# A change to a kernel

A Trainium2 kernel in raw Bass. Each change is traced through the code before it is run; then its result is given, and at the end why.

## The inputs

The reference program's inputs, by name, type and shape:

~~~text
L0_attn_x: float32 [8, 256, 128]
L0_attn_in_w: float32 [256, 128]
L0_attn_in_b: float32 [256]
L0_attn_conv_w: float32 [256, 1, 4]
L0_attn_conv_b: float32 [256]
L0_attn_xp_w: float32 [32, 256]
L0_attn_xp_b: float32 [32]
L0_attn_out_w: float32 [128, 16]
L0_attn_out_b: float32 [128]
L0_ffn_w1_w: float32 [512, 128]
L0_ffn_w1_s: float32 [512]
L0_ffn_w2_w: float32 [512, 128]
L0_ffn_w2_s: float32 [512]
L0_ffn_h1_w: float32 [512, 512]
L0_ffn_h1_s: float32 [512]
L0_ffn_h2_w: float32 [512, 512]
L0_ffn_h2_s: float32 [512]
L0_ffn_w3_w: float32 [128, 512]
L0_ffn_w3_s: float32 [128]
L1_attn_wq: float32 [128, 1024]
L1_attn_wk: float32 [128, 1024]
L1_attn_wv: float32 [128, 1024]
L1_attn_wo: float32 [1024, 128]
L1_attn_W1: float32 [16, 64, 64]
L1_attn_b1: float32 [16, 1, 64]
L1_attn_theta: float32 [16, 64, 1]
L1_attn_theta_bias: float32 [16, 1, 1]
L1_attn_alpha: float32 [64]
L1_attn_gamma: float32 [16, 1, 64]
L1_attn_beta: float32 [16, 1, 64]
L1_ffn_gate_w: float32 [8, 128]
L1_ffn_gate_b: float32 [8]
L1_ffn_w1: float32 [8, 128, 512]
L1_ffn_b1: float32 [8, 512]
L1_ffn_w2: float32 [8, 512, 128]
L1_ffn_b2: float32 [8, 128]
L1_ffn_sw1: float32 [128, 512]
L1_ffn_sb1: float32 [512]
L1_ffn_sw2: float32 [512, 128]
L1_ffn_sb2: float32 [128]
~~~

## The kernel

This version passes the check below. Parts that the changes do not touch are left out, as marked.

~~~python
from contextlib import ExitStack
import concourse.bass as bass
from concourse import mybir
F32 = mybir.dt.float32
F32R = mybir.dt.float32r
U32 = mybir.dt.uint32
ALU = mybir.AluOpType
ACT = mybir.ActivationFunctionType
AX_X = mybir.AxisListType.X
P = 128
BATCH, SEQ, D = 8, 256, 128
TOK = BATCH * SEQ
NB = 512
NBLK = TOK // NB
BPB = NB // SEQ
# ... lines 16 to 20 left out
NH, HD, CH = 16, 64, 64
NCH = SEQ // CH
NQ = NH // 2
QD = NQ * HD
EXP = 8
# ... lines 26 to 40 left out
M_CENTER, M_MEAN, M_NEG, M_IDENT = range(4)
class Signal:
    def __init__(self, sem, per):
        self.sem, self.per = sem, per
    def at(self, i, k):
        return i * self.per + (k + self.per)
    def before(self, i, k):
        return i * self.per + k
def build(nc, a, out):
    with ExitStack() as ctx:
        def sb(name, shape, dt=F32):
            return ctx.enter_context(nc.sbuf_tensor(name, shape, dt))
        def sem(name):
            return ctx.enter_context(nc.semaphore(name))
# ... lines 55 to 61 left out
        mats = sb("mats", [P, 4 * P])
        cols = sb("cols", [P, NCOLS])
        def mat(n):
            return mats[:, n * P:(n + 1) * P]
# ... lines 66 to 76 left out
        xb_s = sb("xb_s", [P, 2, NB], F32R)
        shift = sb("shift", [HALF + 1, NH * HD], F32R)
        both = sb("both", [HALF + 1, P], F32R)
# ... lines 80 to 83 left out
        xgT = sb("xgT", [P, 2, NB])
# ... lines 85 to 95 left out
        e_init = sb("e_init", [P, NH * HD])
# ... lines 97 to 104 left out
        hpad = cut(DC * BPB * (PAD + SEQ)).rearrange("p (c b s) -> p c b s", c=DC, b=BPB)
        conv = cut(DC * NB).rearrange("p (c n) -> p c n", c=DC)
        hs = cut(DC * NB).rearrange("p (c n) -> p c n", c=DC)
        u0 = cut(KC * NB).rearrange("p (c n) -> p c n", c=KC)
        g1 = cut(KC * NB).rearrange("p (c n) -> p c n", c=KC)
        g2 = u0
        ssm = cut(5 * NB).rearrange("p (c n) -> p c n", c=5)
        res = cut(NB)
        used[0] = DC * BPB * (PAD + SEQ)
        used[0] = 0
        xkT = cut(NQ * NB).rearrange("p (q n) -> p q n", q=NQ)
        xqT = cut(NQ * NB).rearrange("p (q n) -> p q n", q=NQ)
        hid = cut(KC * NB).rearrange("p (f n) -> p f n", f=KC)
        hidt = cut(2 * KC * P).rearrange("p (b f t) -> p b f t", b=2, f=KC)
        eta_all = cut(NT * NH)
        combT = l0[0:EXP, 5 * NH * HD:5 * NH * HD + NB]
        xh, gx, eg, esum, ktok = (l0[:, n * NH * HD:(n + 1) * NH * HD] for n in range(5))
# ... lines 122 to 124 left out
        wst = sb("wst", [P, BPB, QD])
# ... lines 126 to 135 left out
        lsq = got[:, 1].rearrange("p k d -> p (k d)")[:, 0:NB]
# ... lines 137 to 151 left out
        rows, steps, ends, tiles, bases = (acc[:, 1536 + n:1536 + n + w] for n, w in (
            (0, 4 * QUADS), (64, NT), (80, EXP), (88, EXP), (96, EXP)))
# ... lines 154 to 157 left out
        ps = ctx.enter_context(nc.psum_tensor("ps", [P, 8 * NB], F32))
        def bank(n, rows=P, a0=0):
            return ps[a0:a0 + rows, n * NB:(n + 1) * NB]
# ... lines 161 to 175 left out
        a_pad = signal("a_pad", DC)
        a_conv = signal("a_conv", DC)
        a_hs = signal("a_hs", DC)
        a_w12 = signal("a_w12", KC)
        a_silu = signal("a_silu", KC)
        a_u = signal("a_u", KC)
        a_h1 = signal("a_h1", KC)
        a_g1 = signal("a_g1", KC)
        a_h2 = signal("a_h2", KC)
        a_g2 = signal("a_g2", KC)
        a_xp = signal("a_xp", 1)
        a_ex = signal("a_ex", 5)
        a_b = signal("a_b", 2)
        a_y = signal("a_y", BPB)
        a_o = signal("a_o", 1)
        a_w3 = signal("a_w3", 1)
        a_res = signal("a_res", 2)
        a_step = sem("a_step")
        p_dve, p_pe, p_pool = sem("p_dve"), sem("p_pe"), sem("p_pool")
        b_gate, b_gz, b_th, b_idx, b_comb, b_ct, b_ctc = (
            sem(n) for n in ("b_gate", "b_gz", "b_th", "b_idx", "b_comb", "b_ct", "b_ctc"))
        b_eta, c_st = sem("b_eta"), sem("c_st")
        b_xs = signal("b_xs", 2)
        x_st = [sem("x_st" + str(i)) for i in range(NBLK)]
        x_ld = sem("x_ld")
        b_cld = signal("b_cld", 16)
        b_mask, b_rank, b_pos, b_tile, b_bias = (sem(n) for n in ("b_mask", "b_rank", "b_pos", "b_tile", "b_bias"))
        zeroed, z_st = sem("zeroed"), sem("z_st")
        x_sc, g_ld = sem("x_sc"), [sem("g_ld" + str(b)) for b in range(NBLK)]
        xg_ld, w_ld, y_st = ([sem(n + str(m)) for m in range(k)] for n, k in (("xg_ld", 2), ("w_ld", 3), ("y_st", 2)))
        g_sc, f_pe, f_res = (sem(n) for n in ("g_sc", "f_pe", "f_res"))
        r_pe, r_act, r_dve = sem("r_pe"), sem("r_act"), sem("r_dve")
        z_pe = signal("z_pe", 2 * NCH)
        z_sq = signal("z_sq", 2 * NCH)
        z_ve = signal("z_ve", 2 * NCH)
        z_r = signal("z_r", 2 * NCH)
        z_xh = signal("z_xh", 2 * NCH)
        z_eg = signal("z_eg", 2 * NCH)
        z_es = signal("z_es", 2 * NCH)
        q_pe = signal("q_pe", 2 * NCH)
        q_sq = signal("q_sq", 2 * NCH)
        q_ve = signal("q_ve", 2 * NCH)
        q_r = signal("q_r", 2 * NCH)
        q_n = signal("q_n", 2 * NCH)
        t_out = signal("t_out", 1)
        t_res = signal("t_res", 1)
        t_dma = sem("t_dma")
        b_step = sem("b_step")
        norms = [(0, 0), (0, 1), (0, 2), (1, 0), (0, 3), (1, 1), (1, 2), (1, 3)]
        norm_no = {k: n for n, k in enumerate(norms)}
        def next_norms(i):
            if i == NBLK - 1:
                return [(1, i - 1)]
            return [(0, i + 1)] + ([(1, i - 1)] if i else [])
        slots = []
        def take_slot(key, s, v):
            slots.append((key, s, v))
        def slot_norm(key):
            take_slot(("norm",) + key, ln_rb, norm_no[key] + 1)
        slot_norm((0, 0))
        for i in range(NBLK):
            for m in range(DC):
                take_slot(("in", i, m), a_pad.sem, a_pad.at(i, m + 1))
            for m in range(KC):
                take_slot(("w1", i, m), a_silu.sem, a_silu.at(i, m + 1))
                take_slot(("w2", i, m), a_u.sem, a_u.at(i, m + 1))
            for m in range(KC):
                take_slot(("h1", i, m), a_g1.sem, a_g1.at(i, m + 1))
            slot_norm(next_norms(i)[0])
            for m in range(KC):
                take_slot(("h2", i, m), a_g2.sem, a_g2.at(i, m + 1))
            if i == NBLK - 1:
                take_slot(("gate", 0, 0), b_gz, 1)
            if len(next_norms(i)) == 2:
                slot_norm(next_norms(i)[1])
            take_slot(("xp", i, 0), a_ex.sem, a_ex.at(i, 4))
            take_slot(("w3", i, 0), a_res.sem, a_res.at(i, 1))
            take_slot(("out", i, 0), a_res.sem, a_res.at(i, 2))
            if i == 0:
                take_slot(("prep", 0, 0), p_dve, 3)
        slot_no = {k: n for n, (k, _, _) in enumerate(slots)}
        last_slot = {n % 7: (s, v) for n, (_, s, v) in enumerate(slots)}
        def slot_bank(*key):
            return bank(2) if key == ("norm", 1, NBLK - 1) else bank(slot_no[key] % 7)
        RING0 = 4
        ring = []
        def ring_pair(kind, i, c, who):
            ring.extend(((kind, i, (c, p)), who) for p in range(2))
        def ring_each(kind, i, who):
            ring.extend(((kind, i, q), who) for q in range(NQ))
        def ring_shared(i):
            ring.extend((("su", i, f), r_act) for f in range(KC))
        TILES = 4 * QUADS
        STEPS = {(0, 3): 5, (1, 0): 5, (1, 1): 2, (1, 2): 6, (1, 3): 5,
# ... lines 270 to 290 left out
        for i in range(NBLK):
            ring_pair("kt", i, 0, r_act)
            if i:
                ring_pair("v", i - 1, 2, r_act)
            ring_tiles(steps_of(i, 0, 0, 3))
            ring_pair("t", i, 1, r_act)
            if i == 0:
                ring_shared(0)
            ring_tiles(steps_of(i, 0, 3, 9))
            ring_pair("w", i, 0, r_dve)
            ring_pair("kt", i, 1, r_act)
            if i:
                ring_pair("v", i - 1, 3, r_act)
            ring_tiles(steps_of(i, 1, 0, 1))
            ring_each("q", i, r_act)
            ring_tiles(steps_of(i, 1, 1, 9))
            ring_pair("t", i, 2, r_act)
            ring_pair("w", i, 1, r_dve)
            ring_pair("kt", i, 2, r_act)
            if i:
                ring_shared(i)
            ring_tiles(steps_of(i, 2, 0, 1))
            ring_pair("v", i, 0, r_act)
            ring_tiles(steps_of(i, 2, 1, 4))
            ring_pair("t", i, 3, r_act)
            ring_tiles(steps_of(i, 2, 4, 9))
            ring_pair("w", i, 2, r_dve)
            ring_pair("kt", i, 3, r_act)
            ring_pair("v", i, 1, r_act)
            ring_tiles(steps_of(i, 3, 0, 3))
            if i + 1 < NBLK:
                ring_each("k", i + 1, r_act)
                ring_tiles(steps_of(i, 3, 3, 4))
                ring_pair("t", i + 1, 0, r_act)
            ring_tiles(steps_of(i, 3, 4, 9))
            ring_pair("w", i, 3, r_dve)
        ring_pair("v", NBLK - 1, 2, r_act)
        ring_pair("v", NBLK - 1, 3, r_act)
        ring_no = {k: n for n, (k, _) in enumerate(ring)}
        taken_no = {}
        for s in (r_act, r_dve):
            taken_no.update({k: n + 1 for n, k in enumerate(k for k, who in ring if who is s)})
        bank7 = [("out", 0), ("out", 1), ("out", 2), ("fin", 0), ("fin", 1), ("fin", 2), ("out", 3)]
        def ring_bank(key):
# ... lines 335 to 340 stand in the diff
            return t.rearrange("p (c b k) -> p b c k", b=BPB, c=NCH)
        def over_d(t):
            return t.unsqueeze(2).to_broadcast([P, NQ, HD])
        def qd(t):
            return t.rearrange("p (q d) -> p q d", q=NQ)
        def blk(i):
            return bass.ds(i * NB, NB)
        block = ctx.enter_context(nc.Block())
        @block.sync
        def _(sp):
            for s in credited:
                sp.sem_inc(s.sem, s.per)
            sp.dma_start(mats[:, :], a["mats"]).then_inc(ld_x, 16)
            sp.dma_start(x_sb[:, blk(0)], a["xT"][:, blk(0)]).then_inc(ld_x, 16)
            sp.dma_start(in_w, a["in_w"]).then_inc(ld_a, 16)
            sp.dma_start(cols[:, :], a["cols"]).then_inc(ld_small, 16)
            sp.dma_start(w1[:, :], a["w1"]).then_inc(ld_a, 16)
            sp.dma_start(w2[:, :], a["w2"]).then_inc(ld_a, 16)
            for i in range(1, NBLK):
                sp.dma_start(x_sb[:, blk(i)], a["xT"][:, blk(i)]).then_inc(ld_xr, 16)
            sp.dma_start(xp_w[:, :, :], a["xp_w"]).then_inc(ld_a, 16)
            sp.dma_start(xp_b, a["xp_b"]).then_inc(ld_a, 16)
            sp.dma_start(ones, a["ones"]).then_inc(ld_a, 16)
            sp.dma_start(out_w, a["out_w"]).then_inc(ld_a, 16)
            sp.dma_start(h1[:, :, :], a["h1"]).then_inc(ld_b, 16)
            sp.dma_start(h2[:, :, :], a["h2"]).then_inc(ld_b, 16)
            sp.dma_start(w3[:, :, :], a["w3"]).then_inc(ld_b, 16)
            for dst, name in ((wq_f, "wq"), (wk_f, "wk"), (wv_f, "wv"), (mb2[:, :], "mb2"),
                              (gate_w, "gate_w"), (w_init[:, :], "w_init")):
                sp.dma_start(dst, a[name]).then_inc(ld_c, 16)
            sp.dma_start(e_init[:, :], a["e_init"]).then_inc(ld_c, 16)
            sp.dma_start(wo[:, :, :], a["wo"]).then_inc(ld_c, 16)
            sp.dma_start(gg[:, :], a["gamma_row"].partition_broadcast(P)).then_inc(ld_c, 16)
            sp.dma_start(gb[:, :], a["beta_row"].partition_broadcast(P)).then_inc(ld_c, 16)
            sp.dma_start(wqT, a["wqT"]).then_inc(ld_c, 16)
            sp.dma_start(wkT, a["wkT"]).then_inc(ld_c, 16)
            sp.dma_start(sw2[:, :, :], a["mw2"][:, EXP * KC:, :]).then_inc(ld_m, 16)
            sp.dma_start(sw1_f, a["mw1"][:, EXP, :]).then_inc(ld_s, 16)
            sp.wait_ge(zeroed, 1)
            sp.dma_start(xs_dram.rearrange("(t p) d -> p t d", p=P),
                         zeros.unsqueeze(1).to_broadcast([P, SLOTS // P, D])).then_inc(z_st, 16)
            for i in range(NBLK):
                sp.wait_ge(a_res.sem, a_res.at(i, 2))
                sp.dma_start(x_dram[:, blk(i)], x_sb[:, blk(i)]).then_inc(x_st[i], 16)
# ... lines 385 to 428 left out
            for i in range(NBLK):
# ... lines 430 to 433 left out
                sp.dma_start(out[:, i * NB:(i + 1) * NB], acc[:, i * NB:(i + 1) * NB]).then_inc(t_dma, 16)
            sp.wait_ge(t_dma, NBLK * 16)
        @block.gpsimd
        def _(pool):
# ... lines 438 to 479 left out
            def split_tokens(i):
                pool.tensor_copy(xb_s[:, 0], xn[:, i * NB:(i + 1) * NB]).then_inc(b_xs.sem, 1)
                pool.wait_ge(b_xs.sem, b_xs.at(i, 1))
                pool.tensor_tensor(xb_s[:, 1], xn[:, i * NB:(i + 1) * NB], xb_s[:, 0],
# ... lines 484 to 537 left out
        def _(pe):
# ... lines 539 to 544 left out
            def centre(turn, i):
# ... lines 546 to 554 left out
                pe.matmul(bank(7), mat(M_CENTER), x_sb[:, blk(i)], start=True, stop=True).then_inc(ln_centred, 1)
            def squares_mean(turn, i):
# ... lines 557 to 562 left out
                for j in range(NB // P):
                    mm = pe.matmul(to[:, j:j + 1], lsq[:, j * P:(j + 1) * P], mats[:, M_MEAN * P:M_MEAN * P + 1],
                                   start=True, stop=True)
                mm.then_inc(ln_var, 1)
            def spread_over(turn, i):
                pe.wait_ge(ln_dg, norm_no[turn, i] + 1)
                pe.matmul(slot_bank("norm", turn, i), mat(M_MEAN), lsq, start=True, stop=True).then_inc(ln_bc, 1)
# ... lines 570 to 588 left out
            for i in range(NBLK):
# ... lines 590 to 604 left out
                for k in range(KC):
                    pe.wait_ge(a_u.sem, a_u.at(i, k + 1))
                    for m in range(KC):
                        mm = pe.matmul(to[m], h1[:, k, m * P:(m + 1) * P], u0[:, k],
                                       start=(k == 0), stop=(k == KC - 1), skip_group_check=True)
# ... lines 610 to 615 left out
                for k in range(KC):
                    pe.wait_ge(a_g1.sem, a_g1.at(i, k + 1))
                    for m in range(KC):
                        mm = pe.matmul(to[m], h2[:, k, m * P:(m + 1) * P], g1[:, k],
                                       start=(k == 0), stop=(k == KC - 1), skip_group_check=True)
# ... lines 621 to 643 left out
                pe.wait_ge(a_y.sem, a_y.at(i, BPB))
# ... lines 645 to 649 left out
            def free(kind, i, which):
# ... lines 651 to 656 left out
                return bank(ring_bank((kind, i, which)))
# ... lines 658 to 670 left out
            def project_targets(i, c):
                for p in range(2):
                    to = free("t", i, (c, p))
                    product(to, lambda s: xb_s[:, s, c * P:(c + 1) * P], lambda s: by_parity(wt[:, s], p), False)
                    pe.matmul(to, both[:, :], by_parity(shift, p), start=False, stop=True).then_inc(r_pe, 1)
            def turn(kind, i, c, pair):
                for s in range(2):
                    to = free(kind, i, (c, s))
                    for n in range(4):
                        mm = pe.transpose(to[:, n * P:(n + 1) * P], pair(4 * s + n), mat(M_IDENT))
# ... lines 681 to 683 left out
            def turn_queries(i, c):
                pe.wait_ge(q_n.sem, q_n.at(i, 2 * c + 2))
                turn("v", i, c, lambda q: sq2[:, q * P:(q + 1) * P])
            def shared_up(i):
                for f in range(KC):
                    product(free("su", i, f), lambda s: sw1[:, s, f * P:(f + 1) * P],
                            lambda s: xb_s[:, s]).then_inc(r_pe, 1)
            def slots_turned(n):
                pe.wait_ge(xg_ld[n % 2], 16 * (n // 2 + 1))
                to = free("qt", n, 0)
                for t in range(4):
                    mm = pe.transpose(to[:, t * P:(t + 1) * P], xg[:, n % 2, t], mat(M_IDENT))
                mm.then_inc(r_pe, 1)
            def tile_up(k):
                n, t = divmod(k, 4)
                pe.wait_ge(r_act, taken_no["qt", n, 0])
                pe.wait_ge(w_ld[k % 3], 32 * (k // 3 + 1))
                to = free("mu", k, 0)
                for f in range(KC):
                    mm = pe.matmul(to[:, f * P:(f + 1) * P], wtile[:, k % 3, 0, f * P:(f + 1) * P],
                                   xgT[:, n % 2, t * P:(t + 1) * P], start=True, stop=True)
                mm.then_inc(r_pe, 1)
            def tile_down(k):
                pe.wait_ge(r_act, taken_no["mu", k, 0])
                to = free("y", k, 0)
                for f in range(KC):
                    mm = pe.matmul(to[:, 0:P], hidt[:, k % 2, f], wtile[:, k % 3, 1, f * P:(f + 1) * P],
                                   start=(f == 0), stop=(f == KC - 1))
                mm.then_inc(r_pe, 1)
            def tiles(steps):
                for k in steps:
                    if k == 0:
                        slots_turned(0)
                    if k >= 2:
                        tile_down(k - 2)
                    if (k + 1) % 4 == 0 and k + 1 < TILES:
                        slots_turned((k + 1) // 4)
                    if k < TILES:
                        tile_up(k)
            def bank7_free(kind, n):
                at = bank7.index((kind, n))
                if at:
                    who, k = bank7[at - 1]
                    if who == "out":
                        pe.wait_ge(t_res.sem, t_res.at(k, 1))
                    else:
                        pe.wait_ge(f_res, k + 1)
            def through(to, x, w, i, c, done, first):
                if not first:
                    pe.wait_ge(r_dve, taken_no["w", i, (c if done is q_pe else c - 1, 1)])
                for p in range(2):
                    for q in range(NQ):
                        for b in range(BPB):
                            r = slice(64 * p, 64 * p + 64)
                            at = (to + p) * NB + q * HD
                            fr = c * P + b * CH
# ... lines 740 to 752 stand in the diff
                else:
                    pe.wait_ge(r_act, taken_no["k", i, NQ - 1])
                    through(0, xkT, lambda r, b, q: w_init[r, q * HD:(q + 1) * HD], i, c, z_pe, True)
            def queries_through(i, c):
                pe.wait_ge(q_n.sem, q_n.at(i, 2 * c) if c else q_n.before(i, 2 * NCH))
# ... lines 758 to 766 stand in the diff
                to = [free("w", i, (c, b)) for b in range(BPB)]
                pe.wait_ge(z_eg.sem, z_eg.at(i, 2 * c + 2))
                for b in range(BPB):
                    for q in range(NQ):
                        for p in range(2):
                            r = slice(64 * b, 64 * b + 64)
                            nat = slice((2 * q + p) * HD, (2 * q + p + 1) * HD)
                            mm = pe.matmul(to[b][64 * p:64 * p + 64, q * HD:(q + 1) * HD],
                                           ktok[r, nat], eg[r, nat], start=True, stop=True,
                                           skip_group_check=True)
                    mm.then_inc(r_pe, 1)
            def project_out(i):
                bank7_free("out", i)
                pe.wait_ge(b_cld.sem, b_cld.at(i, 16))
                pe.wait_ge(r_act, taken_no["su", i, KC - 1])
                pe.wait_ge(ld_m, 16)
                pe.matmul(bank(7), wqo[:, :], xn[:, i * NB:(i + 1) * NB], start=True, stop=False, skip_group_check=True)
                pe.matmul(bank(7), mb2[:, :], combT[:, :], start=False, stop=False, skip_group_check=True)
                for f in range(KC):
                    pe.matmul(bank(7), sw2[:, f], hid[:, f], start=False, stop=False, skip_group_check=True)
            def project_rest(i, a, z):
                pe.wait_ge(r_act, taken_no["v", i, (z - 1, 1)])
                for q in range(NQ):
                    mm = pe.matmul(bank(7)[:, a * P:z * P], wo[:, q], xqT[:, q, a * P:z * P], start=False,
                                   stop=(q == NQ - 1),
                                   skip_group_check=True)
                if z == NCH:
                    mm.then_inc(t_out.sem, 1)
            def routed_rows(b, first):
                pe.wait_ge(g_sc, b + 1)
                for k in range(8):
                    mm = pe.matmul(bank(7)[:, k // 2 * P:(k // 2 + 1) * P], got[:, b, k], mat(M_IDENT),
                                   start=(first and k % 2 == 0), stop=(first and k % 2 == 1), skip_group_check=not first)
                return mm
            def routed_out(b):
                bank7_free("fin", b)
                routed_rows(b, True).then_inc(f_pe, 1)
            def tokens_turned(g):
                to = free("x", 0, g)
                for n in range(4):
                    mm = pe.transpose(to[:, n * P:(n + 1) * P], xn[:, (4 * g + n) * P:(4 * g + n + 1) * P],
                                      mat(M_IDENT))
                mm.then_inc(r_pe, 1)
            def ranks():
                pe.wait_ge(b_comb, 1)
                pe.transpose(bank(3)[:, 3 * P:4 * P], comb_all, mat(M_IDENT)).then_inc(b_ct, 1)
                pe.wait_ge(b_mask, 1)
                pe.matmul(bank(2)[:, 0:P], lower, mask, start=True, stop=False)
                pe.matmul(bank(2)[:, 0:P], all_ones, ahead, start=False, stop=True)
                pe.matmul(bank(2)[:, P:P + EXP], all_ones, within.rearrange("p (e j) -> p e j", e=EXP)[:, :, NT - 1],
                          start=True, stop=True).then_inc(b_rank, 1)
            project_keys(0, 0, 3)
            centre(1, NBLK - 1)
            project_keys(0, 3, NQ)
            squares_mean(1, NBLK - 1)
            for g in range(3):
                tokens_turned(g)
            project_targets(0, 0)
            spread_over(1, NBLK - 1)
            pe.wait_ge(ln_out.sem, ln_out.at(norm_no[1, NBLK - 1], 1))
            pe.wait_ge(*last_slot[3])
            gates(bank(3), NT - NCH, NT)
# ... lines 829 to 840 stand in the diff
                if i:
                    turn_queries(i - 1, 2)
                tiles(steps_of(i, 0, 0, 1))
                if i:
                    queries_through(i - 1, NCH - 1)
                tiles(steps_of(i, 0, 1, 3))
                project_targets(i, 1)
                if i == 0:
                    shared_up(0)
                    ranks()
                tiles(steps_of(i, 0, 3, 9))
                if i:
                    project_out(i - 1)
                to_next(i, 0)
                turn_keys(i, 1)
                if i:
                    turn_queries(i - 1, 3)
                tiles(steps_of(i, 1, 0, 1))
                if i:
                    project_rest(i - 1, 0, NCH)
                project_queries(i)
                tiles(steps_of(i, 1, 1, 9))
                queries_through(i, 0)
                project_targets(i, 2)
                to_next(i, 1)
                turn_keys(i, 2)
                if i:
                    shared_up(i)
                tiles(steps_of(i, 2, 0, 1))
                turn_queries(i, 0)
                queries_through(i, 1)
                tiles(steps_of(i, 2, 1, 4))
                if i == NBLK - 1:
                    routed_out(0)
                project_targets(i, 3)
                tiles(steps_of(i, 2, 4, 9))
                to_next(i, 2)
                turn_keys(i, 3)
                turn_queries(i, 1)
                tiles(steps_of(i, 3, 0, 1))
                queries_through(i, 2)
                tiles(steps_of(i, 3, 1, 3))
                if i == NBLK - 1:
                    routed_out(1)
                if i + 1 < NBLK:
# ... lines 886 to 893 stand in the diff
            turn_queries(NBLK - 1, 2)
            queries_through(NBLK - 1, 3)
            routed_out(2)
            project_out(NBLK - 1)
            routed_rows(NBLK - 1, False)
            project_rest(NBLK - 1, 0, 3)
            turn_queries(NBLK - 1, 3)
            project_rest(NBLK - 1, 3, NCH)
        @block.scalar
        def _(act):
            def squared(turn, i):
                n = norm_no[turn, i]
                act.wait_ge(ln_centred, n + 1)
                act.activation(lsq, bank(7), ACT.Square).then_inc(ln_sq, 1)
            def spread_in(turn, i):
                n = norm_no[turn, i]
                act.wait_ge(ln_bc, n + 1)
                act.activation(lsq, slot_bank("norm", turn, i), ACT.Copy).then_inc(ln_rb, 1)
            def gates_in(n, a, z):
                act.wait_ge(b_gz, n)
                act.activation(route[:, a:z], route[:, a:z], ACT.Tanh, scale=0.5).then_inc(b_th, 1)
            act.wait_ge(eps_set, 6)
            act.activation(small[:, 100:102], eps_ln, ACT.Square)
            squared(0, 0)
            spread_in(0, 0)
            act.wait_ge(ld_small, 16)
            act.wait_ge(pads_set, 1)
            for i in range(NBLK):
                ahead_of = next_norms(i)
                for m in range(DC):
                    act.wait_ge(a_in.sem, a_in.at(i, m + 1))
                    act.wait_ge(a_conv.sem, a_conv.before(i, m + 1))
                    act.activation(hpad[:, m, :, PAD:PAD + SEQ],
                                   slot_bank("in", i, m).rearrange("p (b s) -> p b s", b=BPB),
                                   ACT.Identity, bias=col("in_b", m)).then_inc(a_pad.sem, 1)
                for m in range(KC):
                    act.wait_ge(a_w12.sem, a_w12.at(i, m + 1))
                    if m == 0:
                        act.wait_ge(a_w3.sem, a_w3.before(i, 1))
                    act.activation(u0[:, m], slot_bank("w1", i, m), ACT.Silu,
                                   scale=col("w1_s", m)).then_inc(a_silu.sem, 1)
                squared(*ahead_of[0])
                for m in range(KC):
                    act.wait_ge(a_h1.sem, a_h1.at(i, m + 1))
# ... lines 938 to 940 left out
                for m in range(DC):
                    act.wait_ge(a_conv.sem, a_conv.at(i, m + 1))
                    act.activation(hs[:, m], conv[:, m], ACT.Silu, bias=col("conv_b", m)).then_inc(a_hs.sem, 1)
# ... lines 944 to 952 left out
                act.wait_ge(a_y.sem, a_y.before(i, BPB))
# ... lines 954 to 963 left out
            def take(kind, i, which):
                act.wait_ge(r_pe, ring_no[kind, i, which] + 1)
                return bank(ring_bank((kind, i, which)))
# ... lines 967 to 988 left out
            def key_squares(i, c):
                for p in range(2):
                    act.wait_ge(z_pe.sem, z_pe.at(i, 2 * c + p + 1))
                    act.wait_ge(z_eg.sem, z_eg.at(i, 2 * c) if c else z_eg.before(i, 2 * NCH))
                    act.activation(sq[:, p * QD:(p + 1) * QD], bank(p), ACT.Square).then_inc(z_sq.sem, 1)
            def query_squares(i, c):
                for p in range(2):
                    act.wait_ge(q_pe.sem, q_pe.at(i, 2 * c + p + 1))
                    act.activation(sq2[:, p * QD:(p + 1) * QD], bank(2 + p), ACT.Square)\
                        .then_inc(q_sq.sem, 1)
            def shared_gelus(i):
                act.wait_ge(t_out.sem, t_out.before(i, 1))
                for f in range(KC):
                    act.activation(hid[:, f], take("su", i, f), ACT.Gelu,
                                   bias=col("b1", EXP * KC + f)).then_inc(r_act, 1)
# ... lines 1004 to 1008 left out
            def tile_gelus(k):
# ... lines 1010 to 1014 left out
                for f in range(KC):
                    ins = act.activation(hidt[:, k % 2, f], src[:, f * P:(f + 1) * P], ACT.Gelu,
                                         bias=b1t[:, k * KC + f:k * KC + f + 1])
# ... lines 1018 to 1119 left out
        def _(dve):
            tt, ts, stt = dve.tensor_tensor, dve.tensor_scalar, dve.scalar_tensor_tensor
            def deviations(turn, i):
                dve.wait_ge(ln_var, norm_no[turn, i] + 1)
                ts(dev[:, 0:4], slot_bank("norm", turn, i)[:, 0:4], LN_EPS, None, ALU.add).then_inc(ln_sd, 1)
            def diagonals(turn, i):
                dve.wait_ge(ln_rs, norm_no[turn, i] + 1)
                for j in range(NB // P):
                    ins = ts(lsq[:, j * P:(j + 1) * P], mat(M_IDENT), dev[:, j:j + 1], float(P), ALU.mult, ALU.mult)
                ins.then_inc(ln_dg, 1)
            def normalised(turn, i):
                dve.wait_ge(ln_rb, norm_no[turn, i] + 1)
                o = xn[:, blk(i)]
                if turn:
                    tt(by_chunk(o), by_batch(bank(7)), by_batch(lsq), ALU.mult).then_inc(ln_out.sem, 1)
                else:
                    tt(o, bank(7), lsq, ALU.mult).then_inc(ln_out.sem, 1)
# ... lines 1137 to 1149 left out
            def scaled_weights():
# ... lines 1151 to 1153 left out
                step(stt(be_wo[:, :], col("sb2"), 0.1, be_wo[:, :], ALU.mult, ALU.add))
# ... lines 1155 to 1157 left out
                step(dve.tensor_tensor_scan(lower, all_ones, mat(M_IDENT), 0.0, ALU.mult, ALU.add))
                step(tt(lower, lower, mat(M_IDENT), ALU.subtract))
                step(dve.tensor_tensor_scan(rows, all_ones[:, 0:4 * QUADS], all_ones[:, 0:4 * QUADS], 0.0,
                                            ALU.mult, ALU.add))
                step(ts(steps, rows[:, 0:NT], 1.0, float(P), ALU.subtract, ALU.mult))
            def centred_states():
                step(dve.tensor_reduce(pstat[:, 0:NQ], qd(w_init[:, :]), AX_X, ALU.add))
                step(ts(pstat[:, 0:NQ], pstat[:, 0:NQ], 1.0 / HD, None, ALU.mult))
                step(tt(qd(w_init[:, :]), qd(w_init[:, :]), over_d(pstat[:, 0:NQ]), ALU.subtract))
                e3 = e_init[:, :].rearrange("p (h d) -> p h d", d=HD)
                step(dve.tensor_reduce(pstat[:, 0:NH], e3, AX_X, ALU.add))
                step(ts(pstat[:, 0:NH], pstat[:, 0:NH], 1.0 / HD, None, ALU.mult))
                step(tt(e3, pstat[:, 0:NH].unsqueeze(2).to_broadcast([P, NH, HD]), e3, ALU.subtract))
                step(tt(t1, col("alpha"), col("inv_index"), ALU.add))
                step(ts(te, t1, 0.0, 0.5 / HD, ALU.max, ALU.mult))
                assert done[0] == PREP
            def scores(n, src, a, z):
                dve.wait_ge(b_gate, n)
                tt(route[:, a:z], src[:, 0:(z - a) * (NH + EXP)].rearrange("p (j w) -> p j w", w=NH + EXP),
                   col("theta_bias", 0, NH + EXP).unsqueeze(1).to_broadcast([P, z - a, NH + EXP]),
                   ALU.add).then_inc(b_gz, 1)
            at_idx = idx.bitcast(U32).rearrange("p (j e) -> p j e", e=EXP)
            def best_two(n, a, z):
                dve.wait_ge(b_th, n)
                link(ts(score.rearrange("p (j e) -> p j e", e=EXP)[:, a:z], route[:, a:z, NH:NH + EXP], 1.0, 0.5,
                        ALU.add, ALU.mult))
                link(ts(eta_all.rearrange("p (j h) -> p j h", h=NH)[:, a:z], route[:, a:z, 0:NH], 1.0, te, ALU.add,
# ... lines 1185 to 1201 left out
            for i in range(NBLK):
# ... lines 1203 to 1207 left out
                for m in range(DC):
                    dve.wait_ge(a_pad.sem, a_pad.at(i, m + 1))
                    dve.wait_ge(a_hs.sem, a_hs.before(i, m + 1))
                    o = conv[:, m].rearrange("p (b s) -> p b s", b=BPB)
                    ts(o, hpad[:, m, :, 0:SEQ], col("conv_w", m * TAPS), None, ALU.mult).then_inc(a_step, 1)
                    for t in range(1, TAPS):
                        dve.wait_ge(a_step, i * (DC * (TAPS - 1)) + (m * (TAPS - 1) + t))
                        ins = stt(o, hpad[:, m, :, t:t + SEQ], col("conv_w", m * TAPS + t), o, ALU.mult, ALU.add)
# ... lines 1216 to 1232 left out
                stt(ssm[0:NST, 3], ssm[0:NST, 3], 1.0, ssm[0:NST, 1], ALU.add, ALU.mult).then_inc(a_b.sem, 1)
# ... lines 1234 to 1238 left out
                for b in range(BPB):
                    s = slice(b * SEQ, (b + 1) * SEQ)
                    dve.tensor_tensor_scan(ssm[0:NST, 4, s], ssm[0:NST, 0, s], ssm[0:NST, 3, s], 0.0,
                                           ALU.mult, ALU.add).then_inc(a_y.sem, 1)
                dve.wait_ge(a_w3.sem, a_w3.at(i, 1))
                stt(res[:, :], slot_bank("w3", i, 0), col("w3_s"), x_sb[:, blk(i)], ALU.mult,
                    ALU.add).then_inc(a_res.sem, 1)
                dve.wait_ge(a_res.sem, a_res.at(i, 1))
                dve.wait_ge(a_o.sem, a_o.at(i, 1))
                stt(x_sb[:, blk(i)], slot_bank("out", i, 0), col("out_b"), res[:, :], ALU.add,
                    ALU.add).then_inc(a_res.sem, 1)
# ... lines 1250 to 1261 left out
            def take(kind, i, which):
                dve.wait_ge(r_pe, ring_no[kind, i, which] + 1)
                return bank(ring_bank((kind, i, which)))
            def key_variances(i, c):
                ve = small[:, 0:16]
                for p in range(2):
                    h = ve[:, 8 * p:8 * p + 8]
                    dve.wait_ge(z_sq.sem, z_sq.at(i, 2 * c + p + 1))
                    link(dve.tensor_reduce(h, qd(sq[:, p * QD:(p + 1) * QD]), AX_X, ALU.add))
                    ts(h, h, 1.0 / HD, TTT_EPS, ALU.mult, ALU.add).then_inc(z_ve.sem, 1)
            def query_variances(i, c):
                v2 = small[:, 224:240]
                for p in range(2):
                    h = v2[:, 8 * p:8 * p + 8]
                    dve.wait_ge(q_sq.sem, q_sq.at(i, 2 * c + p + 1))
                    link(dve.tensor_reduce(h, qd(sq2[:, p * QD:(p + 1) * QD]), AX_X, ALU.add))
                    ts(h, h, 1.0 / HD, TTT_EPS, ALU.mult, ALU.add).then_inc(q_ve.sem, 1)
            def normalise_queries(i, c):
                for p in range(2):
                    dve.wait_ge(q_r.sem, q_r.at(i, 2 * c + p + 1))
                    tt(by_parity(sq2, p), qd(bank(2 + p)), over_d(small[:, 240 + 8 * p:248 + 8 * p]),
                       ALU.mult).then_inc(q_n.sem, 1)
            def finish(i):
                dve.wait_ge(t_out.sem, t_out.at(i, 1))
                dve.wait_ge(x_ld, 16)
                o = by_batch(acc[:, i * NB:(i + 1) * NB])
                for b in range(BPB):
                    ins = stt(o[:, b], by_chunk(bank(7))[:, b], be_wo[:, 0:1], o[:, b], ALU.add, ALU.add)
                ins.then_inc(t_res.sem, 1)
            def add_routed(i):
                dve.wait_ge(f_pe, i + 1)
                dve.wait_ge(t_res.sem, t_res.at(i, 1))
                o = by_batch(acc[:, i * NB:(i + 1) * NB])
                tt(o, by_chunk(bank(7)), o, ALU.add).then_inc(f_res, 1)
            def weights(i, c):
                for b in range(BPB):
                    tt(wst[:, b], (w_init[:, :] if c == 0 else wst[:, b]), take("w", i, (c, b)),
                       ALU.subtract).then_inc(r_dve, 1)
            ev, od = slice(0, QD), slice(QD, 2 * QD)
            e8, o8 = slice(0, 8), slice(8, 16)
            rr, ce = small[:, 16:32], small[:, 64:80]
            sums = [small[:, 32:48], small[:, 48:64]]
            def gradients(i, c, past):
                half = (slice(0, QD), slice(QD, 2 * QD))
                eight = (slice(0, 8), slice(8, 16))
                def normal(p):
                    dve.wait_ge(z_r.sem, z_r.at(i, 2 * c + p + 1))
                    tt(qd(xh[:, half[p]]), qd(bank(p)), over_d(rr[:, eight[p]]), ALU.mult).then_inc(z_xh.sem, 1)
                def scaled(p):
                    dve.wait_ge(z_xh.sem, z_xh.at(i, 2 * c + p + 1))
                    return link_later(tt(qd(gx[:, half[p]]), qd(xh[:, half[p]]), by_parity(gg, p), ALU.mult))
                def shifted(p):
                    dve.wait_ge(r_act, taken_no["t", i, (c, p)])
                    return link_later(tt(gx[:, half[p]], gx[:, half[p]], ttok[:, c % 2, half[p]], ALU.add))
                def by_normal(p):
                    return link_later(tt(sq[:, half[p]], gx[:, half[p]], xh[:, half[p]], ALU.mult))
                def summed(p, n):
                    return link_later(dve.tensor_reduce(sums[p][:, 8 * n:8 * n + 8], qd((gx, sq)[n][:, half[p]]),
                                                        AX_X, ALU.add))
                def means(p):
                    return link_later(ts(sums[p], sums[p], 1.0 / HD, None, ALU.mult))
                def along(p):
                    return link_later(tt(qd(sq[:, half[p]]), qd(xh[:, half[p]]), over_d(sums[p][:, 8:16]), ALU.mult))
                def less_along(p):
                    return link_later(tt(gx[:, half[p]], gx[:, half[p]], sq[:, half[p]], ALU.subtract))
                def less_mean(p):
                    return link_later(tt(qd(gx[:, half[p]]), qd(gx[:, half[p]]), over_d(sums[p][:, 0:8]), ALU.subtract))
                def stepped(p):
                    tt(by_parity(eg, p), qd(gx[:, half[p]]), over_d(ce[:, eight[p]]), ALU.mult).then_inc(z_eg.sem, 1)
                def totalled(p):
# ... lines 1332 to 1339 stand in the diff
                a = shifted(0)
                normal(1)
                after(a)
                a = by_normal(0)
                b = scaled(1)
                m = summed(0, 0)
                after(b)
                b = shifted(1)
                after(a)
                a = summed(0, 1)
                after(b)
                b = by_normal(1)
                after(a)
                a = means(0)
                if c == NCH - 1:
                    query_variances(*past)
                summed(1, 0)
                after(a)
                a = along(0)
                after(b)
                b = summed(1, 1)
                after(a)
                a = less_along(0)
                after(b)
                b = means(1)
                e = link_later(tt(ce, rr, eta_all[:, (i * NCH + c) * NH:(i * NCH + c + 1) * NH], ALU.mult))
                after(a)
                a = less_mean(0)
                after(b)
                b = along(1)
                after(max(a, e))
                stepped(0)
                after(b)
                b = less_along(1)
                totalled(0)
                after(b)
                b = less_mean(1)
                after(b)
                stepped(1)
                totalled(1)
            scores(2, bank(3), NT - NCH, NT)
            key_variances(0, 0)
            best_two(2, NT - NCH, NT)
            t3 = top.rearrange("p (j e) -> p j e", e=EXP)
            link(dve.tensor_copy(idf, at_idx[:, :, 0:2]))
            link(tt(tsum, t3[:, :, 0:1], t3[:, :, 1:2], ALU.add))
            link(ts(tsum, tsum, TOPK_EPS, None, ALU.add))
            link(dve.reciprocal(tsum, tsum))
            share_of = share.rearrange("p (s j) -> p j s", s=2)
            link(tt(share_of, t3[:, :, 0:2], tsum.to_broadcast([P, NT, 2]), ALU.mult))
# ... lines 1390 to 1393 left out
            link(tt(first, nos, idf[:, :, 0:1].to_broadcast([P, NT, EXP]), ALU.is_equal))
            link(tt(second, nos, idf[:, :, 1:2].to_broadcast([P, NT, EXP]), ALU.is_equal))
            link(tt(comb, first, share_of[:, :, 0:1].to_broadcast([P, NT, EXP]), ALU.mult))
            link(tt(c1, second, share_of[:, :, 1:2].to_broadcast([P, NT, EXP]), ALU.mult))
            tt(comb, comb, c1, ALU.add).then_inc(b_comb, 1)
            link(tt(mask.rearrange("p (e j) -> p j e", e=EXP), first, second, ALU.add))
            link(dve.tensor_tensor_scan(within, ahead, mask, 0.0, ALU.mult, ALU.add))
            tt(ahead, within, mask, ALU.subtract).then_inc(b_mask, 1)
            dve.wait_ge(b_ct, 1)
            dve.tensor_copy(combT_all, bank(3)[:, 3 * P:4 * P]).then_inc(b_ctc, 1)
# ... lines 1404 to 1408 left out
            link(tt(by_expert(full), per_expert(bank(2)[:, P:P + EXP], NT),
                    steps.unsqueeze(1).to_broadcast([P, EXP, NT]), ALU.is_gt))
            link(dve.tensor_reduce(tiles, by_expert(full), AX_X, ALU.add))
            link(dve.tensor_tensor_scan(ends, all_ones[:, 0:EXP], tiles, 0.0, ALU.mult, ALU.add))
            link(tt(bases, ends, tiles, ALU.subtract))
            link(ts(bases, bases, float(P), None, ALU.mult))
            link(tt(by_expert(slot), by_expert(bank(2)[:, 0:P]), per_expert(bases, NT), ALU.add))
            slot_of = slot.rearrange("p (e j) -> p j e", e=EXP)
            link(tt(first, first, slot_of, ALU.mult))
            link(tt(second, second, slot_of, ALU.mult))
            link(dve.tensor_reduce(posf[:, 0:NT], first, AX_X, ALU.add))
            link(dve.tensor_reduce(posf[:, NT:2 * NT], second, AX_X, ALU.add))
            dve.tensor_copy(pos[:, :], posf).then_inc(b_pos, 1)
            def tile_tables():
# ... lines 1423 to 1426 left out
                link(tt(by_tile(matched), over_e(rows), ends.unsqueeze(1).to_broadcast([P, 4 * QUADS, EXP]),
                        ALU.is_gt))
                link(dve.tensor_reduce(expert_of, by_tile(matched), AX_X, ALU.add))
                link(ts(expert_of, expert_of, float(EXP - 1), None, ALU.min))
                dve.tensor_copy(tile_e[:, :], expert_of).then_inc(b_tile, 1)
                link(tt(by_tile(matched), over_e(expert_of),
                        col("expert_no", 0, EXP).unsqueeze(1).to_broadcast([P, 4 * QUADS, EXP]), ALU.is_equal))
                t4 = table.rearrange("p (t f e) -> p t f e", f=KC, e=EXP)
                for f in range(KC):
                    ins = tt(t4[:, :, f], by_tile(matched),
# ... lines 1437 to 1439 left out
                dve.tensor_reduce(b1t[:, :], table.rearrange("p (t e) -> p t e", e=EXP), AX_X, ALU.add)\
# ... lines 1441 to 1466 left out
def kernel(**v):
# ... lines 1468 to 1483 left out
    same = half[:, None] == half[None, :]
    eye = np.eye(P, dtype=f)
    mats = np.concatenate([eye - f(1 / P), np.full((P, P), 1 / P, f), -same.astype(f),
# ... lines 1487 to 1504 left out
        at, n = COLS[name]
# ... lines 1506 to 1515 left out
    e_init = np.zeros((P, NH * HD), f)
    e_init[0] = e_init[64] = T("b1").reshape(NH * HD)
    arrays = {
        "xT": A("x").reshape(TOK, D).T, "mats": mats, "cols": cols,
        "in_w": A("in_w").T, "w1": M("w1_w").T, "w2": M("w2_w").T,
        "h1": chunks(M("h1_w").T, KC), "h2": chunks(M("h2_w").T, KC), "w3": chunks(M("w3_w").T, KC),
        "xp_w": xp_w, "xp_b": xp_b, "ones": np.ones((1, NB), f), "out_w": A("out_w").T,
# ... lines 1523 to 1526 left out
        "e_init": e_init,
# ... lines 1528 to 1541 left out
~~~

## The check

Each version is built for the chip and then run in the instruction-level simulator with its race detector on. The run must end, and the outputs must be finite and agree with the reference within bounds. A version can fail by a data race, a semaphore race, a deadlock, NaN or inf, wrong values, a read of memory that it has not written, or a refusal by the build. The simulator fills memory that was never written with NaN and refuses most reads of bytes that still belong to an earlier tile.

## Change 1, to the kernel above

~~~diff
--- before.py
+++ after.py
@@ -335,6 +335,8 @@
             return RING0 + ring_no[key] % 3
         def by_parity(t, p):
             return t[:, :].rearrange("p (q h d) -> p h q d", h=2, d=HD)[:, p]
+        def half_of(t, b):
+            return by_parity(t, 1)[64 * b:64 * b + 64]
         def by_batch(t):
             return t.rearrange("p (b c k) -> p b c k", b=BPB, c=NCH)
         def by_chunk(t):
@@ -740,13 +742,20 @@
                             mm = pe.matmul(ps[64 * b:64 * b + 64, at:at + HD], x[r, q, fr:fr + CH],
                                            w(r, b, q), start=False, stop=True, skip_group_check=True)
                     mm.then_inc(done.sem, 1)
-            def key_bias(i, c, p):
+            def bias(to, sums):
+                for p in range(2):
+                    for b in range(BPB):
+                        a = 1 - b if p else b
+                        pe.matmul(ps[64 * b:64 * b + 64, (to + p) * NB:(to + p + 1) * NB],
+                                  mats[64 * a:64 * a + 64, M_NEG * P + 64 * a:M_NEG * P + 64 * a + 64],
+                                  by_parity(sums, p)[64 * a:64 * a + 64], start=True, stop=False,
+                                  skip_group_check=True)
+            def key_bias(i, c):
                 if c:
-                    pe.wait_ge(z_es.sem, z_es.at(i, 2 * c + p - 1))
+                    pe.wait_ge(z_es.sem, z_es.at(i, 2 * c))
                 else:
                     pe.wait_ge(z_xh.sem, z_xh.before(i, 2 * NCH))
-                pe.matmul(bank(p), mat(M_NEG), by_parity(esum if c else e_init, p), start=True, stop=False,
-                          skip_group_check=True)
+                bias(0, esum if c else e_init)
             def keys_through(i, c):
                 if c:
                     through(0, xkT, lambda r, b, q: wst[r, b, q * HD:(q + 1) * HD], i, c, z_pe, False)
@@ -758,9 +767,7 @@
                 if c == 0:
                     pe.wait_ge(r_act, taken_no["q", i, NQ - 1])
                 pe.wait_ge(z_es.sem, z_es.at(i, 2 * c + 2))
-                for p in range(2):
-                    pe.matmul(bank(2 + p), mat(M_NEG), by_parity(esum, p), start=True, stop=False,
-                              skip_group_check=True)
+                bias(2, esum)
                 through(2, xqT, lambda r, b, q: wst[r, b, q * HD:(q + 1) * HD], i, c, q_pe, False)
             def updates(i, c):
                 pe.wait_ge(r_act, taken_no["kt", i, (c, 1)])
@@ -829,12 +836,11 @@
             tokens_turned(3)
             for p in range(2):
                 pe.wait_ge(*last_slot[p])
-                key_bias(0, 0, p)
+            key_bias(0, 0)
             keys_through(0, 0)
             def to_next(i, c):
-                key_bias(i, c + 1, 0)
                 updates(i, c)
-                key_bias(i, c + 1, 1)
+                key_bias(i, c + 1)
                 keys_through(i, c + 1)
             for i in range(NBLK):
                 turn_keys(i, 0)
@@ -886,8 +892,7 @@
                     project_keys(i + 1)
                     tiles(steps_of(i, 3, 3, 4))
                     project_targets(i + 1, 0)
-                    for p in range(2):
-                        key_bias(i + 1, 0, p)
+                    key_bias(i + 1, 0)
                     keys_through(i + 1, 0)
                 tiles(steps_of(i, 3, 4, 9))
                 updates(i, 3)
@@ -1332,8 +1337,12 @@
                     dve.wait_ge(z_eg.sem, z_eg.at(i, 2 * c + p + 1))
                     if p == 0 and (c or i):
                         dve.wait_ge(q_pe.sem, q_pe.at(i, 2 * c) if c else q_pe.at(i - 1, 2 * NCH))
-                    tt(by_parity(esum, p), by_parity(e_init if c == 0 else esum, p), by_parity(eg, p),
-                       ALU.add).then_inc(z_es.sem, 1)
+                    past_sum = e_init if c == 0 else esum
+                    if p == 0:
+                        tt(by_parity(esum, 0), by_parity(past_sum, 0), by_parity(eg, 0), ALU.add).then_inc(z_es.sem, 1)
+                    else:
+                        tt(half_of(esum, 0), half_of(past_sum, 0), half_of(eg, 1), ALU.add)
+                        tt(half_of(esum, 1), half_of(past_sum, 1), half_of(eg, 0), ALU.add).then_inc(z_es.sem, 1)
                 normal(0)
                 a = scaled(0)
                 after(a)
~~~

### Trace

1. The diff, hunk by hunk.
   - `half_of(t, b)`: the odd-parity columns of `t`, partitions `64*b` to `64*b+63`.
   - `bias(to, sums)`: four matmuls with K=64 and M=64 into banks `to` and `to+1`. For odd parity, the source half is `1 - b`.
   - `key_bias(i, c)`: covers both parities and waits on `z_es.at(i, 2*c)`, or on `z_xh.before` for c=0. It touches banks 0 and 1, `esum` and `e_init`.
   - `queries_through`: its two full matmuls become `bias(2, esum)`, in banks 2 and 3.
   - Start, `to_next` and block end: a single `key_bias` call. In `to_next` it now follows `updates`.
   - `totalled(1)`: one [128, 512] add becomes two 64-partition adds that cross halves of `eg`. One `z_es` increment remains.

2. Shapes in `bias`, to=0.
   - p=0, b=0: a=0, stationary `mats[0:64, M_NEG*128 : +64]`, moving `by_parity(sums, 0)[0:64]` of 8*64=512 columns, output `ps[0:64, 0:512]`.
   - p=0, b=1: a=1, rows 64-127, stationary columns 64-127 of M_NEG, output partitions 64-127 of bank 0.
   - p=1, b=0: a=1, source rows 64-127, output `ps[0:64, 512:1024]`.
   - p=1, b=1: a=0, source rows 0-63, output partitions 64-127 of bank 1.
   - M_NEG is `-same`, so each diagonal 64x64 block is all -1. Each output is 512 fp32, exactly one bank. The shapes close.

3. Do the values survive the swap?
   - At c=0 the source is `e_init`, with `e_init[0] = e_init[64] = b1`. Both halves hold the same data, so a=1-b gives the same sum.
   - After chunk 0, odd `esum[0:64]` = `e_init[0:64]` + `eg[64:128]`, the data of batch 1. Odd `esum[64:128]` gets batch 0's.
   - The bias for b=1, p=1 reads half 0, which is batch 1. The past half is always the same half of `esum`, so chunks 1 to 3 keep the same swap. Values agree, assuming no unprinted line reads `esum`.

4. Does start=True over half a bank clear the other half's written bits? The Trainium skill's PSUM page states that the clear covers the bank times the quadrants written. Output 0:64 clears quadrants 0 and 1; 64:128 clears 2 and 3. Every `through` matmul that adds with start=False comes afterwards. No partial sum is lost.

5. Do waits still cover the banks and `esum`?
   - `key_bias(0, 1)` waits on `z_es.at(0, 2)` = 0+(2+8) = 10: credit 8 plus both totals of chunk 0. `totalled(1)` follows both `normal` reads of banks 0 and 1, so the banks are free.
   - For i=0, c=3: value 6+8=14, six totals. For i=3, c=1: 24+10=34. These equal the old p=1 waits.
   - `totalled(1)` still gives one increment, on the second add, so the count per chunk is 2. The counts close.

6. Can `esum` be overwritten under a PE read? `totalled(0)` waits on `q_pe.at(i, 2*c)` before chunk c's sum, which covers `queries_through(i, c-1)`. `totalled(1)` comes later in the same Vector stream. The key read of chunk c precedes `z_pe`, on which chunk c's gradients depend. Both reads come before the overwrite.

7. Could moving `key_bias(i, c+1)` behind `updates(i, c)` close a cycle? `updates` needs `z_eg.at(i, 2*c+2)` and its ring banks. Both steps come from `gradients(i, c)`, which does not need `key_bias(i, c+1)`. The ring's order of takes is unchanged. No cycle.

8. Are the two `bias` row tiles legal beside each other?
   - Bank 0 receives row tile 0 into columns 0-63 and row tile 64 into columns 64-127, in disjoint quadrants.
   - The first `through` product for p=0, b=1 then comes from row 0 into bank 0, partitions 64-127, where bias p=0, b=1 wrote from row 64.
   - The `r_dve` or `r_act` wait in front does not name the bias matmul's completion. On the chip, different row tiles on one bank and quadrant can collide if they overlap. Whether a detector reports it is not settled by the code. A possible, schedule-dependent fault.

9. Operands of the new Vector adds.
   - `tt(half_of(esum, 0), half_of(past_sum, 0), half_of(eg, 1), ALU.add)`: output starts at partition 0, in0 at 0, in1 at 64. All are SBUF fp32: `e_init` is printed as `sb("e_init", [P, NH * HD])`. `esum` is a slice of `l0`, the storage that supplies `ktok` and `combT` to matmuls, and PE reads only SBUF. `eg` is another slice of `l0`.
   - The second add has in0 at 64 and in1 at 0.
   - Is a two-input Vector add with different input partitions allowed? The Trainium skill's VectorE page states that the compiler back end compares the start partitions of the SBUF inputs of `tensor_tensor` and refuses the instruction with NCC_IBIR297 when they differ. 0 and 64 differ, in both adds and for every i and c, so the condition is met statically.

10. Would the pair hang if it were accepted? By the same page's model, the second add's in0 starts in quadrant 2 while the last SBUF read started in quadrant 0, so it is held until the first finishes. The next ordinary instruction starts at 0 against R=2 and is held too. No hang, and the held start also puts the first add before the `z_es` increment.

11. Weighing. Values, semaphore counts and the order of `esum` reads hold. Step 8 is possible only when matmuls overlap. Step 9 is certain, independent of schedule, and met before any instruction runs: two SBUF inputs of one `tensor_tensor` start at partitions 0 and 64. The forecast is a refusal by the build. The remaining doubt is whether the build applies that comparison; if not, the version would probably run through with right values.

Verdict before the run: the build refuses it (chance of passing: 20 in 100).

### Result

The version failed with a data race.

~~~text
PsumBankConflict: PSUM bank conflict (core 0): PE WRITE(ps) and the earlier PE WRITE(ps) both use PSUM bank 0, partitions 64-95, and nothing orders them: the earlier instruction is PE instruction #338 and engine PE is only synchronized with PE instructions through #328. PSUM collision: two Tensor Engine matmuls from different row tiles (stationary operands at SBUF partitions 64 and 0, tiling mode 64x64) write the same PSUM bank quadrant (partitions 64-127 and 64-127) without ordering. The PE array runs different row tiles of one tiling mode concurrently; on trn2 this is NRT error 1004 (PSUM_COLLISION) at 4 or more fp32 columns per matmul and silently wrong sums at 1-2 columns.
Prior Instruction I-1782 :  PE Matmult out=[dt.float32@ps_set+262144:[[4096, 64], [1, 512]]] in=[dt.float32@e_init_set+65536:[[1024, 64], [128, 8], [1, 64]], dt.float32@mats_set+33088:[[512, 64], [1, 64]]] start_tensor_calc=True stop_tensor_calc=False tile_size=(64, 64) tile_position=(64, 64) 
Current Instruction I-1787 :  PE Matmult out=[dt.float32@ps_set+262144:[[4096, 64], [1, 64]]] in=[dt.float32@w_init_set:[[512, 64], [1, 64]], dt.float32@work_set+64:[[12288, 64], [1, 64]]] start_tensor_calc=False stop_tensor_calc=True tile_size=(64, 64) tile_position=(0, 64) 
~~~

## Trying a fix

Step 8 found it: I-1782 is bias(0, e_init) at p=0, b=1 (tile position (64, 64)), I-1787 its product (tile position (0, 64)), both in bank 0. p=1, b=1 repeats it, as does bias(2, esum). The repair needs bias completion before the products.

~~~diff
--- before.py
+++ after.py
@@ -192,4 +192,5 @@
         a_res = signal("a_res", 2)
         a_step = sem("a_step")
+        bias_in = sem("bias_in")
         p_dve, p_pe, p_pool = sem("p_dve"), sem("p_pe"), sem("p_pool")
         b_gate, b_gz, b_th, b_idx, b_comb, b_ct, b_ctc = (
@@ -743,12 +744,16 @@
                                            w(r, b, q), start=False, stop=True, skip_group_check=True)
                     mm.then_inc(done.sem, 1)
+            biased = [0]
             def bias(to, sums):
                 for p in range(2):
                     for b in range(BPB):
                         a = 1 - b if p else b
-                        pe.matmul(ps[64 * b:64 * b + 64, (to + p) * NB:(to + p + 1) * NB],
+                        mm = pe.matmul(ps[64 * b:64 * b + 64, (to + p) * NB:(to + p + 1) * NB],
                                   mats[64 * a:64 * a + 64, M_NEG * P + 64 * a:M_NEG * P + 64 * a + 64],
                                   by_parity(sums, p)[64 * a:64 * a + 64], start=True, stop=False,
                                   skip_group_check=True)
+                mm.then_inc(bias_in, 1)
+                biased[0] += 1
+                pe.wait_ge(bias_in, biased[0])
             def key_bias(i, c):
                 if c:
~~~

Matmuls complete in program order, so the last bias matmul's increment covers all four, and the wait stands before every product of both callers. The count rises by one per call, and the next increment follows the wait. PE waits only for its own earlier work, so no cycle arises. The remaining risk is a fault the first stop hid, chiefly in the Vector adds whose inputs start at partitions 0 and 64; the build let them through, so passing is likely. Chance of passing: 82 in 100.

The patched version passed the check.

The run confirms that a wait on the bias matmuls' completion removes the conflict; the patched version was not run on a chip. The fault is cured, with all four K=64 matmuls and the swap kept. By the rule per bank and quadrant, only the two b=1 pairs of each call need the order, so the b=0 products, whose row tile is that of their bias, lose a permitted overlap with it.

## Why change 1 failed

The rule that decides the case comes from the Trainium skill's PSUM page and the message: two different row tiles of one tiling mode must not write one bank and quadrant unordered. Before the change, the bias with `mat(M_NEG)` was one 128-row matmul, so no 64-row bias tile could run beside a product tile. A chip is harmed too: error 1004 was measured for such writes at 4 or more fp32 columns.

The trace in hindsight. Step 8 saw that the waits before `through` do not cover the bias. It then called the fault "possible, schedule-dependent" and left the detector open, and step 11 ranked it below step 9. The PSUM page already leaves the ordering of row tiles to software, so the missing wait was decisive from `a = 1 - b if p else b` against `r = slice(64 * p, 64 * p + 64)`. Step 8 also missed the p=1, b=1 pair in bank 1, and the same two pairs in banks 2 and 3.

Step 9 rightly found the start partitions unequal. Step 11 took NCC_IBIR297 as a refusal by this build and called it certain while leaving open whether the build applies the comparison. Its fallback, that the version would otherwise probably run through with right values, was false too: the build took the adds and the missing order stopped the run. The patched version keeps both `half_of` adds, with SBUF inputs starting at partitions 0 and 64, and passes, so the check's build accepts them. By the page that step 9 cites, the compiler back end would refuse these adds; this build did not. Step 10's model of held instructions clears the hang on the page's terms; no chip run shows it.

The numbers 10, 14 and 34 in step 5 recount correctly.

To carry over. When a matmul is split into smaller row tiles, compare for every bank and quadrant the stationary operand's start partition with that of the next matmuls of the same tiling mode writing there; where they differ, look for a wait that implies the earlier matmul has completed, by its own increment or that of a later matmul, or for an explicit PE drain between them, because order on the PE queue is not enough across row tiles.
